# A change to a kernel

A Trainium2 kernel in Tile for eight cores. Each change is traced through the code before it is run; then its result is given, and at the end why.

## The inputs

From the reference program:

~~~python
kernel_name = 'mk_sandwich_d1_jaxref_r4_922294'
~~~

The reference program's inputs, by name, type and shape, before any split over the cores:

~~~text
L0_attn_x: bfloat16 [4, 2048, 256]
L0_attn_w_q: bfloat16 [256, 256]
L0_attn_w_k: bfloat16 [256, 256]
L0_attn_w_v: bfloat16 [256, 256]
L0_attn_w_o: bfloat16 [256, 256]
L0_attn_b_o: bfloat16 [256]
L0_ffn_gate_w: bfloat16 [8, 256]
L0_ffn_gate_b: bfloat16 [8]
L0_ffn_w1: bfloat16 [8, 512, 256]
L0_ffn_b1: bfloat16 [8, 512]
L0_ffn_w3: bfloat16 [8, 512, 256]
L0_ffn_b3: bfloat16 [8, 512]
L0_ffn_w2: bfloat16 [8, 256, 256]
L0_ffn_b2: bfloat16 [8, 256]
L0_ffn_sw1: bfloat16 [512, 256]
L0_ffn_sb1: bfloat16 [512]
L0_ffn_sw3: bfloat16 [512, 256]
L0_ffn_sb3: bfloat16 [512]
L0_ffn_sw2: bfloat16 [256, 256]
L0_ffn_sb2: bfloat16 [256]
~~~

## The kernel

This version passes the check below.

~~~python
from collections import deque
import numpy as np
import concourse.bass as bass
import concourse.tile as tile
from concourse import mybir
from concourse.kernels.custom_comms.mesh import tile_mesh_allgather_device
F32 = mybir.dt.float32
BF = mybir.dt.bfloat16
I32 = mybir.dt.int32
AF = mybir.ActivationFunctionType
OP = mybir.AluOpType
AX = mybir.AxisListType
D = 256
S = 2048
NQ = 1024
NE = 8
BIG = 3.0e38
ALL = [list(range(8))]
def input_shard_spec():
    e = ("core_a", "core_b", "hbm")
    return {
        "L0_attn_x": (("core_a", "core_b"), None, None),
        "L0_ffn_w1": (e, None, None),
        "L0_ffn_w3": (e, None, None),
        "L0_ffn_w2": (e, None, None),
        "L0_ffn_sw1": (e, None),
        "L0_ffn_sw3": (e, None),
        "L0_ffn_sw2": (e, None),
        "L0_ffn_b1": (e, None),
        "L0_ffn_b3": (e, None),
        "L0_ffn_sb1": (e,),
        "L0_ffn_sb3": (e,),
    }
def _key_tok(kt, c):
    p = np.arange(128)
    i = 64 * kt + (p % 64)
    return 2 * i + np.where(p < 64, c, 1 - c)
def _masks():
    m = np.zeros((2, 128, 192), np.float32)
    for c in range(2):
        k = _key_tok(2, c)[:, None]
        t = 2 * (128 + np.arange(64))[None, :] + c
        m[c, :, 0:64] = np.where(k <= t, BIG, 0.0)
        k = _key_tok(1, c)[:, None]
        t = 2 * np.arange(128)[None, :] + c
        m[c, :, 64:192] = np.where((k <= t) | ((k < 196) & (t < 196)), BIG, 0.0)
    return m
def _consts():
    c = np.zeros((128, 133), np.float32)
    c[:, 0:128] = np.eye(128)
    for j in range(4):
        c[32 * j + 16, 129 + j] = 1.0
        c[32 * j + 16, 128] = 1.0
    return c
def kernel(tc, ins, outs):
    nc = tc.nc
    nc_v, nc_s, nc_t, nc_g = nc.vector, nc.scalar, nc.tensor, nc.gpsimd
    x_in = ins["L0_attn_x"]
    out = outs[0]
    pid = nc.partition_id()
    par = pid % 2
    opar = 1 - par
    mask_d = nc.inline_tensor(_masks(), name="mask_c")
    const_d = nc.inline_tensor(_consts(), name="const_c")
    with tc.sbuf_pool(name="w", bufs=1) as wp, tc.sbuf_pool(name="mo", bufs=2) as mp, \
            tc.psum_pool(name="sc", bufs=2) as scp, tc.psum_pool(name="hp", bufs=2) as hp, \
            tc.psum_pool(name="yp", bufs=1) as yp, tc.psum_pool(name="vp", bufs=1) as vp:
        tmpc = tc.sbuf_pool(name="tmp", bufs=1)
        tp = tmpc.__enter__()
        xv = x_in[0].rearrange("(k i two) d -> two i k d", i=64, two=2)
        def load_x(a):
            xk = tp.tile([128, 4, D], BF, name="xk", bufs=4)
            nc.sync.dma_start(xk[0:64], xv[bass.ds(par, 1), :, a:a + 4, :].rearrange("o i k d -> (o i) k d"))
            nc.sync.dma_start(xk[64:128], xv[bass.ds(opar, 1), :, a:a + 4, :].rearrange("o i k d -> (o i) k d"))
            return xk
        cst = wp.tile([128, 133], BF, name="cst")
        nc_g.dma_start(cst[:], const_d[:, :])
        xks = [load_x(0)]
        wn = tp.tile([128, 4, 2, D], BF, name="wn")
        for n, k in ((1, "w_k"), (0, "w_q"), (2, "w_v"), (3, "w_o")):
            nc.scalar.dma_start(wn[:, n], ins["L0_attn_" + k].rearrange("(a p) d -> p a d", p=128))
        en = tp.tile([128, 2, 4, D], BF, name="en")
        bcol = tp.tile([128, 2, 4, 1], BF, name="bcol")
        e2 = tp.tile([128, 2, D], BF, name="e2")
        sn = tp.tile([32, 2, 2, D], BF, name="sn")
        scol = tp.tile([32, 2, 2, 1], BF, name="scol")
        s2 = tp.tile([32, D], BF, name="s2")
        for n in range(2):
            k = ("1", "3")[n]
            ev_ = ins["L0_ffn_w" + k][0].rearrange("(a p two) d -> p two a d", p=128, two=2)
            nc.sync.dma_start(en[:, n].rearrange("p (q a) d -> p q a d", q=2), ev_)
        for n in range(2):
            k = ("1", "3")[n]
            bv_ = ins["L0_ffn_b" + k][0].rearrange("(a p two) -> p two a", p=128, two=2)
            nc.sync.dma_start(bcol[:, n].rearrange("p (q a) o -> p q a o", q=2), bv_[:, :, :, None])
            nc.sync.dma_start(sn[:, n], ins["L0_ffn_sw" + k].rearrange("(p two) d -> p two d", two=2))
            nc.sync.dma_start(scol[:, n], ins["L0_ffn_sb" + k].rearrange("(p two) -> p two", two=2)[:, :, None])
        nc.sync.dma_start(e2[:], ins["L0_ffn_w2"][0].rearrange("(a p) f -> p a f", p=128))
        nc.sync.dma_start(s2[:], ins["L0_ffn_sw2"][:, :])
        for a in (4, 8, 12):
            xks.append(load_x(a))
        xo = wp.tile([128, 8, D], BF, name="xo")
        xq = x_in[0].rearrange("(k i two) d -> two i k d", i=128, two=2)
        nc.sync.dma_start(xo[:], xq[bass.ds(par, 1)].rearrange("o i k d -> (o i) k d"))
        kone = wp.tile([128, 1], F32, name="kone")
        nc_v.tensor_copy(kone[:], cst[:, 128:129])
        msk = wp.tile([128, 192], BF, name="msk")
        nc_g.dma_start(msk[:], mask_d[bass.ds(par, 1), :, :].rearrange("o p f -> (o p) f"))
        ident = cst[:, 0:128]
        sel4 = cst[:, 129:133]
        gn = wp.tile([8, D], BF, name="gn")
        nc_g.dma_start(gn[:], ins["L0_ffn_gate_w"][:, :])
        gb = wp.tile([128, 8], F32, name="gb")
        nc_g.dma_start(gb[:], ins["L0_ffn_gate_b"][None, :].to_broadcast([128, 8]))
        b2n = wp.tile([9, D], BF, name="b2n")
        nc_g.dma_start(b2n[0:8], ins["L0_ffn_b2"][:, :])
        nc_g.dma_start(b2n[8:9], ins["L0_ffn_sb2"][None, :])
        def hb(shape, dt, name):
            return hp.tile(shape, dt, name=name, tag="h")
        def big(shape, dt, name):
            return scp.tile(shape, dt, name=name, tag="sc")
        ev = [0]
        inloop = [False]
        def evac(o, i, bias=None):
            ev[0] += 1
            if ev[0] % 2 == 0:
                if bias is None:
                    nc_s.copy(o, i)
                else:
                    nc_s.activation(o, i, AF.Identity, bias=bias)
            else:
                if bias is None:
                    nc_v.tensor_copy(o, i)
                else:
                    nc_v.tensor_scalar(o, i, bias, None, OP.add)
        def rstd(v, n, tagp):
            y = mp.tile([128, n], F32, name=tagp + "y")
            ve = mp.tile([128, n], F32, name=tagp + "ve")
            t = mp.tile([128, n], F32, name=tagp + "t")
            nc_v.tensor_scalar(ve[:], v, 1e-5, None, OP.add)
            nc_v.tensor_scalar(y[:].bitcast(I32), ve[:].bitcast(I32), -0.5, 1597463007.0, OP.mult, OP.add)
            for _ in range(2):
                nc_v.scalar_tensor_tensor(t[:], y[:], -0.5, y[:], OP.mult, OP.mult)
                nc_v.tensor_tensor(t[:], t[:], ve[:], OP.mult)
                nc_v.scalar_tensor_tensor(y[:], t[:], 1.5, y[:], OP.add, OP.mult)
            return y
        def stats(srcs, tagp):
            n = len(srcs)
            bs = mp.tile([128, n, 6], F32, name=tagp + "bs")
            mv = mp.tile([128, n, 2], F32, name=tagp + "mv")
            for i, s_ in enumerate(srcs):
                nc_v.bn_stats(bs[:, i, :], s_)
                nc_v.bn_aggr(mv[:, i, :], bs[:, i, :])
            return mv, rstd(mv[:, :, 1], n, tagp)
        wqk = tp.tile([128, 2, 2, 512], BF, name="wqk")
        nc_g.memset(wqk[:], 0.0)
        wv = tp.tile([128, 2, D], BF, name="wv")
        wo = wp.tile([128, 4, D], BF, name="wo")
        won = tp.tile([128, 2, 16, 32], BF, name="won")
        nc_g.memset(won[:], 0.0)
        KT = wp.tile([128, 4, S], BF, name="KT")
        QT = wp.tile([128, 4, NQ], BF, name="QT")
        V = wp.tile([128, 16, 16, 32], BF, name="V")
        nc_g.memset(V[:, :, :, 16:32], 0.0)
        nc_g.memset(V[:, :, :, 16:17], 1.0)
        def prep_attn():
            for n in (1, 0, 2):
                ps = big([128, 2, 2, 128], BF, "wtp")
                for dk in range(2):
                    for a in range(2):
                        nc_t.transpose(ps[:, dk, a, :], wn[:, n, a, 128 * dk:128 * dk + 128], ident)
                if n < 2:
                    evac(wqk[:, n].rearrange("p k (h m) -> p k h m", m=32)[:, :, :, 0:16],
                         ps[:].rearrange("p k a (h m) -> p k (a h) m", m=16))
                else:
                    evac(wv[:].rearrange("p a f -> p (a f)"), ps[:].rearrange("p k a f -> p (k a f)"))
        def prep_wo():
            nc_v.tensor_copy(won[:, :, :, 0:16], wn[:, 3].rearrange("p a (h m) -> p a h m", m=16))
            for b in range(2):
                ps = hb([128, 2, 2, 128], BF, "wtp2")
                for g in range(2):
                    for a in range(2):
                        nc_t.transpose(ps[:, g, a, :], won[:, a].rearrange("p h m -> p (h m)")[:, 128 * (2 * b + g):128 * (2 * b + g) + 128], ident)
                evac(wo[:, 2 * b:2 * b + 2].rearrange("p g o -> p (g o)"), ps[:].rearrange("p g a o -> p (g a o)"))
            nc.sync.dma_start(wo[16:17, 0, :], ins["L0_attn_b_o"][None, :])
        def stage(a):
            xk = xks[a]
            mv, rs = stats([xk[:, i, :] for i in range(4)], "l1")
            xl = tp.tile([128, 4, D], BF, name="xl", bufs=2)
            for i in range(4):
                eng = nc_v if a == 0 or i % 2 else nc_g
                eng.tensor_scalar(xl[:, i], xk[:, i], mv[:, i, 0:1], rs[:, i:i + 1], OP.subtract, OP.mult)
            yield
            xT = tp.tile([128, 2, 512], BF, name="xT", bufs=2)
            ps = big([128, 2, 4, 128], BF, "xtp")
            for i in range(4):
                for dk in range(2):
                    nc_t.transpose(ps[:, dk, i, :], xl[:, i, 128 * dk:128 * dk + 128], ident)
            evac(xT[:].rearrange("p k f -> p (k f)"), ps[:].rearrange("p k u f -> p (k u f)"))
            yield
            c0 = 512 * a
            xq_ = [xT[:, dk].rearrange("p (k f) -> p k f", f=128)[:, :, 0:64] for dk in range(2)]
            for g in range(0, 4, 2):
                ps = big([128, 2, 512], F32, "kps")
                for w in range(2):
                    for dk in range(2):
                        nc_t.matmul(ps[:, w], wqk[:, 1, dk, 128 * (g + w):128 * (g + w) + 128], xT[:, dk], start=dk == 0, stop=dk == 1)
                evac(KT[:, g:g + 2, c0:c0 + 512], ps[:], kone[:, 0:1])
                yield
            ps = big([128, 4, 256], F32, "qps")
            for g in range(4):
                for dk in range(2):
                    nc_t.matmul(ps[:, g], wqk[:, 0, dk, 128 * g:128 * g + 128], xq_[dk], start=dk == 0, stop=dk == 1)
            evac(QT[:, :, 256 * a:256 * a + 256], ps[:])
            yield
            ps = big([128, 4, D], F32, "vps")
            for w in range(4):
                for dk in range(2):
                    nc_t.matmul(ps[:, w], xT[:, dk, 128 * w:128 * w + 128], wv[:, dk], start=dk == 0, stop=dk == 1)
            evac(V[:, 4 * a:4 * a + 4, :, 0:16], ps[:].rearrange("p w (h m) -> p w h m", m=16))
            yield
        WC = 2880
        mine = wp.tile([128, WC], BF, name="mine")
        wall = wp.tile([128, 8, WC], BF, name="wall")
        wsh = wp.tile([128, 2, 2, 2, 256], BF, name="wsh")
        gT = wp.tile([128, 2, 8], BF, name="gT")
        def prep_experts():
            ec0 = tp.tile([128, 2, 4], F32, name="ec0")
            nc_v.tensor_copy(ec0[:], en[:, :, :, 0])
            for n in range(2):
                for t in range(4):
                    (nc_g if t % 2 else nc_v).tensor_scalar(en[:, n, t], en[:, n, t], ec0[:, n, t:t + 1], None, OP.subtract)
            nc_v.tensor_copy(en[:, :, :, 0:1], bcol[:])
            sc0 = tp.tile([32, 2, 2], F32, name="sc0")
            nc_v.tensor_copy(sc0[:], sn[:, :, :, 0])
            for n in range(2):
                for q in range(2):
                    nc_g.tensor_scalar(sn[:, n, q], sn[:, n, q], sc0[:, n, q:q + 1], None, OP.subtract)
            nc_v.tensor_copy(sn[:, :, :, 0:1], scol[:])
            yield
            for n in range(2):
                for dk in range(2):
                    ps = hb([128, 4, 128], BF, "etp")
                    for t in range(4):
                        nc_t.transpose(ps[:, t], en[:, n, t, 128 * dk:128 * dk + 128], ident)
                    evac(mine[:, 1024 * n + 512 * dk:1024 * n + 512 * dk + 512], ps[:].rearrange("p t f -> p (t f)"))
                    yield
            ps = hb([128, 2, 2, 128], BF, "etp2")
            for fk in range(2):
                for a in range(2):
                    nc_t.transpose(ps[:, fk, a], e2[:, a, 128 * fk:128 * fk + 128], ident)
            evac(mine[:, 2048:2560], ps[:].rearrange("p k a f -> p (k a f)"))
            yield
            ps = hb([128, 320], BF, "etp3")
            for n in range(2):
                for dk in range(2):
                    for q in range(2):
                        o_ = 128 * n + 64 * dk + 32 * q
                        nc_t.transpose(ps[:, o_:o_ + 32], sn[:, n, q, 128 * dk:128 * dk + 128], ident[0:32, 0:32])
            for fk in range(2):
                nc_t.transpose(ps[:, 256 + 32 * fk:256 + 32 * fk + 32], s2[:, 128 * fk:128 * fk + 128], ident[0:32, 0:32])
            evac(mine[:, 2560:2880], ps[:])
            yield
            tile_mesh_allgather_device(tc, wall[:], mine[:], "R p f -> S p R f", replica_groups=ALL)
        def prep_rest():
            ps = hb([128, 2, 8], BF, "gtp")
            for dk in range(2):
                nc_t.transpose(ps[:, dk], gn[:, 128 * dk:128 * dk + 128], ident[0:8, 0:8])
            nc_v.tensor_copy(gT[:], ps[:])
            for n in range(2):
                for dk in range(2):
                    for q in range(2):
                        o_ = 2560 + 128 * n + 64 * dk + 32 * q
                        nc_g.tensor_copy(wsh[:, n, dk, q].rearrange("p (r f) -> p r f", f=32), wall[:, :, o_:o_ + 32])
        def w13(e, n, dk, par_, half):
            if e < 8:
                o_ = 1024 * n + 512 * dk + 256 * par_ + 128 * half
                return wall[:, e, o_:o_ + 128]
            return wsh[:, n, dk, par_, 128 * half:128 * half + 128]
        def w2(e, fk):
            if e < 8:
                return wall[:, e, 2048 + 256 * fk:2048 + 256 * fk + 256]
            return wall[:, :, 2816 + 32 * fk:2816 + 32 * fk + 32]
        cw_d = nc.dram_tensor("cw_d", [4, 8, 256], BF)
        def post(c, ctx):
            q0, nq, T = 256 * c, 256, 2
            tail = c == 3
            at = hb([128, T, D], F32, "at")
            for t in range(T):
                for hg in range(4):
                    nc_t.matmul(at[:, t], ctx[hg][:, 128 * t:128 * t + 128], wo[:, hg], start=hg == 0, stop=hg == 3)
            mv, rs = stats([at[:, t] for t in range(T)], "l2")
            x1 = mp.tile([128, T, D], F32, name="x1")
            for t in range(T):
                nc_v.tensor_scalar(x1[:, t], at[:, t], mv[:, t, 0:1], rs[:, t:t + 1], OP.subtract, OP.mult)
            yield
            nc_v.tensor_tensor(x1[:], x1[:], xo[:, q0 // 128:q0 // 128 + T], OP.add)
            yield
            mv, rs = stats([x1[:, t] for t in range(T)], "l3")
            xt = mp.tile([128, T, D], BF, name="xt")
            for t in range(T):
                nc_v.tensor_scalar(xt[:, t], x1[:, t], mv[:, t, 0:1], rs[:, t:t + 1], OP.subtract, OP.mult)
            yield
            xtT = mp.tile([128, 2, nq], BF, name="xtT")
            ps = hb([128, 2, T, 128], BF, "xtps")
            for t in range(T):
                for dk in range(2):
                    nc_t.transpose(ps[:, dk, t], xt[:, t, 128 * dk:128 * dk + 128], ident)
            nc_v.tensor_copy(xtT[:].rearrange("p k f -> p (k f)"), ps[:].rearrange("p k t f -> p (k t f)"))
            yield
            lg = hb([128, T, 8], F32, "lg")
            for t in range(T):
                for dk in range(2):
                    nc_t.matmul(lg[:, t], xtT[:, dk, 128 * t:128 * t + 128], gT[:, dk], start=dk == 0, stop=dk == 1)
            nc_g.memset(xtT[0:1, 0, :], 1.0)
            late_ = {}
            moeq.append(moe(c, x1, xtT, late_))
            mx = mp.tile([128, T, 1], F32, name="mx")
            pr = mp.tile([128, T, 8], F32, name="pr")
            bi = mp.tile([128, T, 8], F32, name="bi")
            m8 = mp.tile([128, T, 8], F32, name="m8")
            su = mp.tile([128, T, 1], F32, name="su")
            cwb = mp.tile([128, T, 9], BF, name="cwb")
            nc_g.memset(cwb[:, :, 8:9], 1.0)
            nc_v.tensor_reduce(out=mx[:, :, 0], in_=lg[:], axis=AX.X, op=OP.max)
            nc_v.tensor_tensor(pr[:], lg[:], mx[:].to_broadcast([128, T, 8]), OP.subtract)
            nc_s.activation(pr[:], pr[:], AF.Exp)
            nc_v.tensor_reduce(out=su[:, :, 0], in_=pr[:], axis=AX.X, op=OP.add)
            nc_v.reciprocal(su[:], su[:])
            nc_v.tensor_tensor(pr[:], pr[:], su[:].to_broadcast([128, T, 8]), OP.mult)
            nc_v.tensor_tensor(bi[:], pr[:], gb[:, None, :].to_broadcast([128, T, 8]), OP.add)
            for t in range(T):
                nc_v.max(m8[:, t], bi[:, t])
            nc_v.tensor_tensor(bi[:], bi[:], m8[:, :, 1:2].to_broadcast([128, T, 8]), OP.is_ge)
            nc_v.tensor_tensor(cwb[:, :, 0:8], bi[:], pr[:], OP.mult)
            yield
            cwT = mp.tile([9, nq], BF, name="cwT")
            ps = hb([9, T, 128], BF, "cwt")
            for t in range(T):
                nc_t.transpose(ps[:, t], cwb[:, t], ident)
            nc_v.tensor_copy(cwT[:], ps[:].rearrange("p t f -> p (t f)"))
            cwB = mp.tile([128, 8, nq], BF, name="cwB")
            cwH = mp.tile([8, nq], BF, name="cwH")
            nc_v.tensor_scalar(cwH[:], cwT[0:8, :], 0.5, None, OP.mult)
            nc.sync.dma_start(cw_d[c], cwH[:])
            nc.sync.dma_start(cwB[:], cw_d[c:c + 1].to_broadcast([128, 8, nq]))
            yield
            late_.update(cwT=cwT, cwB=cwB)
        def moe(c, x1, xtT, late_):
            q0, nq, T = 256 * c, 256, 2
            tail = c == 3
            y = yp.tile([128, T, D], F32, name="y", tag="y")
            def down(e, a_, last):
                for t in range(T):
                    for fk in range(2):
                        nc_t.matmul(y[:, t], a_[:, fk, 128 * t:128 * t + 128], w2(e, fk),
                                    start=e == 8 and t == 0 and fk == 0, stop=last and fk == 1 and t == 1)
                    if e == 0:
                        nc_t.matmul(y[:, t], late_["cwT"][:, 128 * t:128 * t + 128], b2n[:], start=False, stop=False)
            P_ = {}
            def front(n, e, half):
                if half == 0:
                    P_[e] = mp.tile([128, 2, 2, nq], BF, name="pe", bufs=3)
                if tail and n % 3:
                    hh = big([128, 2, 2, nq], F32, "hh")
                    h3, h1 = hh[:, 0], hh[:, 1]
                else:
                    h3, h1 = hb([128, 2, nq], F32, "h3")[:], hb([128, 2, nq], F32, "h1")[:]
                for q in range(2):
                    for dk in range(2):
                        nc_t.matmul(h3[:, q], w13(e, 1, dk, q, half), xtT[:, dk], start=dk == 0, stop=dk == 1)
                for q in range(2):
                    for dk in range(2):
                        nc_t.matmul(h1[:, q], w13(e, 0, dk, q, half), xtT[:, dk], start=dk == 0, stop=dk == 1)
                hs = mp.tile([128, 2, nq], BF, name="hs", bufs=3)
                if inloop[0]:
                    nc_v.tensor_copy(hs[:], h3)
                else:
                    nc_s.copy(hs[:], h3)
                nc_v.tensor_tensor(P_[e][:, :, half], h1, hs[:], OP.mult)
            def mid(e):
                pe = P_[e]
                nc_v.tensor_scalar(pe[:], pe[:], 7.0, None, OP.min)
                nc_v.tensor_scalar(pe[:, 1], pe[:, 1], -7.0, 1.0, OP.max, OP.add)
                nc_g.tensor_tensor(pe[:, 1], pe[:, 0], pe[:, 1], OP.mult)
            TH = {}
            def tanh(e):
                TH[e] = mp.tile([128, 2, nq], BF, name="th", bufs=3)
                nc_s.activation(TH[e][:], P_[e][:, 0], AF.Tanh, scale=0.851)
            def gate(e):
                run_hooks()
                while "cwB" not in late_:
                    step(postq)
                th = TH[e]
                if e < 8 and tail:
                    nc_v.scalar_tensor_tensor(th[:], th[:], 1.0, late_["cwB"][:, e:e + 1, :].to_broadcast([128, 2, nq]), OP.add, OP.mult)
                else:
                    nc_v.tensor_scalar(th[:], th[:], 1.0, 0.5 if e == 8 else None, OP.add, OP.mult if e == 8 else OP.bypass)
                    if e < 8:
                        nc_g.tensor_tensor(th[:], th[:], late_["cwB"][:, e:e + 1, :].to_broadcast([128, 2, nq]), OP.mult)
                return th
            def act(e, th):
                aa = mp.tile([128, 2, nq], BF, name="aa", bufs=3)
                nc_v.tensor_tensor(aa[:], th[:], P_[e][:, 1], OP.mult)
                return aa
            order = (8, 0, 1, 2, 3, 4, 5, 6, 7)
            th = None
            dq = []
            for n, e in enumerate(order):
                p = order[n - 1] if n else None
                front(2 * n, e, 0)
                if n:
                    th = gate(p)
                if dq:
                    down(*dq.pop(0), False)
                yield
                front(2 * n + 1, e, 1)
                if n:
                    dq.append((p, act(p, th)))
                mid(e)
                hooks.append((tanh, e))
                yield
            th = gate(7)
            down(*dq.pop(0), False)
            if not tail:
                yield
            aa = act(7, th)
            if not tail:
                yield
            down(7, aa, True)
            mv, rs = stats([y[:, t] for t in range(T)], "l4")
            ln = mp.tile([128, T, D], F32, name="ln", bufs=1)
            for t in range(T):
                nc_v.tensor_scalar(ln[:, t], y[:, t], mv[:, t, 0:1], rs[:, t:t + 1], OP.subtract, OP.mult)
            ot = mp.tile([128, T, D], BF, name="ot", bufs=1)
            (nc_v if tail else nc_g).tensor_tensor(ot[:], ln[:], x1[:], OP.add)
            rx = rxp.tile([128, 8, T, D], BF, name="rx")
            tile_mesh_allgather_device(tc, rx[:], ot[:], "R p t f -> S p R t f", replica_groups=ALL)
            for b in range(4):
                for z in range(2):
                    ov = out[b].rearrange("(k p two) d -> two p k d", p=128, two=2)[z]
                    nc.sync.dma_start(ov[:, T * c:T * c + T], rx[:, 2 * b + z])
            yield
        slots = []
        for c in range(4):
            c0 = len(slots)
            if c == 0:
                slots.append((c, None, [(hg, 2, 128, 128, 128 * hg) for hg in range(4)]))
                slots.append((c, None, [(hg, 3, 192, 64, 64 * hg) for hg in range(4)]))
            for hg in range(4):
                for k in range(2 * c):
                    slots.append((c, hg, [(hg, 2 * k, 0, 256, 0), (hg, 2 * k + 1, 0, 256, 256)]))
                if c == 0:
                    slots.append((c, hg, [(hg, 0, 0, 256, 0), (hg, 1, 0, 256, 256)]))
                else:
                    slots.append((c, hg, [(hg, 4 * c, 0, 256, 256), (hg, 4 * c + 3, 192, 64, 0), (hg, 4 * c + 1, 64, 192, 64)]))
            if c > 0:
                slots.insert(c0 + 2, (c, None, [(hg, 4 * c + 2, 128, 128, 128 * hg) for hg in range(4)]))
        def mtt(ap, m):
            nc_v.tensor_tensor(ap, ap, m, OP.min)
        def mask(P, c, hg, blocks):
            if hg is None:
                w_ = blocks[0][3]
                for b in range(2):
                    v = P[:, b, 0:4 * w_].rearrange("p (g f) -> p g f", f=w_)[:, :, 0:64]
                    mtt(v, msk[:, None, 0:64].to_broadcast([128, 4, 64]))
            elif c == 0:
                mtt(P[:, :, 256:384], msk[:, None, 64:192].to_broadcast([128, 2, 128]))
            elif blocks[0][1] == 4 * c:
                mtt(P[:, :, 256:320], msk[:, None, 0:64].to_broadcast([128, 2, 64]))
                mtt(P[:, :, 0:128].rearrange("p b (g f) -> p b g f", f=64),
                    msk[:, None, None, 0:64].to_broadcast([128, 2, 2, 64]))
        pvt = [None]
        ctxs = {}
        edge = {}
        def pv(c, hg, blocks, Ps):
            todo = [(b_, Ps) for b_ in blocks]
            first = blocks[0][1] == 0
            last = c == 0 or blocks[0][1] == 4 * c
            if first:
                pvt[0] = vp.tile([128, 256], F32, name="pv", tag="pv")
            if last:
                todo += [(b_, P_) for b_, P_ in edge[c] if b_[0] == hg]
            t = pvt[0]
            for n, ((_, kt, lo, w_, off), P_) in enumerate(todo):
                for j in range(4):
                    nc_t.matmul(t[32 * j:32 * j + 32, lo:256], V[:, kt, 4 * hg + j, :], P_[j // 2][:, j % 2, off:off + w_],
                                start=kt == 0, stop=last and n == len(todo) - 1)
            if last:
                cs = mp.tile([128, 256], BF, name="cs", bufs=6)
                nc_v.tensor_copy(cs[:], t[:])
                late.setdefault(c, []).append(cs)
                if hg == 3:
                    postq.append(after(c, late[c] if c < 3 else late[c][3:]))
                elif c == 3 and hg == 2:
                    postq.append(norm(c, late[c][0:3], 2))
        def norm(c, css, pairs):
            n = len(css)
            st_ = hb([128, 4, 2, 4], F32, "st")
            for k, cs in enumerate(css):
                for t in range(2):
                    nc_t.matmul(st_[:, k, t], cs[:, 128 * t:128 * t + 128], sel4, start=True, stop=True)
            rt = mp.tile([128, 4, 2, 4, 1], F32, name="rt")
            nc_v.reciprocal(rt[:, 0:n, :, :, 0], st_[:, 0:n])
            rx_ = mp.tile([128, 4, 2, 128], BF, name="rx_", bufs=1)
            (nc_g if n > 1 else nc_v).tensor_copy(rx_[:, 0:n].rearrange("p k t (j m) -> p (k t j) m", m=32),
                                                  rt[:, 0:n].rearrange("p k t j o -> p (k t j) o").to_broadcast([128, 8 * n, 32]))
            yield
            for k0 in range(0, n, 2):
                m = min(2, n - k0)
                sb = hb([128, 2, 256], F32, "sb")
                for k in range(m):
                    for t in range(2):
                        nc_t.matmul(sb[:, k, 128 * t:128 * t + 128], rx_[:, k0 + k, t], ident, start=True, stop=True)
                for k in range(m):
                    cn = mp.tile([128, 256], BF, name=f"cn{len(ctxs.setdefault(c, []))}")
                    nc_v.tensor_tensor(cn[:], css[k0 + k][:], sb[:, k], OP.mult)
                    ctxs[c].append(cn)
                yield
        def after(c, css):
            yield from norm(c, css, 2)
            yield from post(c, ctxs[c])
        late = {}
        hooks = []
        def run_hooks():
            while hooks:
                f, e = hooks.pop(0)
                f(e)
        postq, moeq = deque(), deque()
        def step(q, n=1):
            while n > 0 and q:
                if next(q[0], StopIteration) is StopIteration:
                    q.popleft()
                else:
                    n -= 1
            return n
        prep_attn()
        for _ in stage(0):
            pass
        xp = prep_experts()
        next(xp)
        for a in range(1, 4):
            for _ in stage(a):
                next(xp, None)
        for _ in xp:
            pass
        prep_wo()
        tmpc.__exit__(None, None, None)
        ppc = tc.sbuf_pool(name="pp", bufs=8, reuse_waits="tile")
        ppool = ppc.__enter__()
        rxc = tc.sbuf_pool(name="rx", bufs=2, reuse_waits="tile")
        rxp = rxc.__enter__()
        inloop[0] = True
        man = tc.manual_schedule(engines={mybir.EngineType.PE, mybir.EngineType.DVE, mybir.EngineType.Activation})
        man.__enter__()
        pend = []
        cur = -1
        masks = []
        for i, (c, hg, blocks) in enumerate(slots):
            if c != cur:
                cur = c
                if c == 1:
                    prep_rest()
            Ps = []
            wid = sum(b_[3] for b_ in blocks)
            for h2 in range(2):
                sc = big([128, 2, 512], F32, "sc")
                P = ppool.tile([128, 2, 512], BF, name="P" if hg is not None else "PL", bufs=8 if hg is not None else 4)
                Ps.append(P)
                for g, kt, lo, w_, off in blocks:
                    for b in range(2):
                        j = 2 * h2 + b
                        nc_t.matmul(sc[:, b, off:off + w_], KT[32 * j:32 * j + 32, g, 128 * kt:128 * kt + 128],
                                    QT[32 * j:32 * j + 32, g, 256 * c + lo:256 * c + 256], start=True, stop=True)
                nc_s.activation(P[:, :, 0:wid], sc[:, :, 0:wid], AF.Exp, scale=0.25)
                if h2 == 0:
                    run_hooks()
            if len(pend) >= 2:
                pv(*pend.pop(0))
            if hg is None:
                edge.setdefault(c, []).extend((b_, Ps) for b_ in blocks)
            else:
                pend.append((c, hg, blocks, Ps))
            for m_ in masks:
                mask(*m_)
            masks = [(P, c, hg, blocks) for P in Ps]
            busy = bool(moeq)
            step(moeq)
            if postq and (i % 2 or not busy):
                step(postq)
        inloop[0] = False
        for m_ in masks:
            mask(*m_)
        for p_ in pend:
            pv(*p_)
            step(postq)
            step(moeq)
        while postq:
            step(postq)
            step(moeq)
        step(moeq, 1000)
        man.__exit__(None, None, None)
        rxc.__exit__(None, None, None)
        ppc.__exit__(None, None, None)
~~~

## The check

Each version is built for the chip and then run in the instruction-level simulator with its race detector on. The run must end, and the outputs must be finite and agree with the reference within bounds. A version can fail by a data race, a semaphore race, a deadlock, NaN or inf, wrong values, a read of memory that it has not written, or a refusal by the build. The simulator fills memory that was never written with NaN and refuses most reads of bytes that still belong to an earlier tile. Tile gives a tile its slot at its first write; tiles of one tag take their slots in the order in which the code first writes them, while other ready work may be reordered; a deadlock over slots is found when the kernel is built.

## Change 1, to the kernel above

~~~diff
--- before.py
+++ after.py
@@ -15,6 +15,7 @@
 NQ = 1024
 NE = 8
 BIG = 3.0e38
+QK_LIMIT = 57600.0
 ALL = [list(range(8))]
 def input_shard_spec():
     e = ("core_a", "core_b", "hbm")
@@ -45,12 +46,22 @@
         t = 2 * np.arange(128)[None, :] + c
         m[c, :, 64:192] = np.where((k <= t) | ((k < 196) & (t < 196)), BIG, 0.0)
     return m
+def _amasks():
+    m = np.zeros((2, 2, 2, 128, 512), np.float32)
+    for c in range(2):
+        k = np.concatenate([_key_tok(kt, c) for kt in range(4)])[None, :]
+        for t in range(2):
+            q = 2 * (128 * t + np.arange(128))[:, None] + c
+            m[c, 0, t] = np.where((k <= q) | ((k < 196) & (q < 196)), 0.0, -1e30)
+            m[c, 1, t] = np.where(k <= q, 0.0, -1e30)
+    return m
 def _consts():
-    c = np.zeros((128, 133), np.float32)
+    c = np.zeros((128, 137), np.float32)
     c[:, 0:128] = np.eye(128)
     for j in range(4):
         c[32 * j + 16, 129 + j] = 1.0
         c[32 * j + 16, 128] = 1.0
+        c[32 * j:32 * j + 16, 133 + j] = 1.0
     return c
 def kernel(tc, ins, outs):
     nc = tc.nc
@@ -61,6 +72,7 @@
     par = pid % 2
     opar = 1 - par
     mask_d = nc.inline_tensor(_masks(), name="mask_c")
+    amask_d = nc.inline_tensor(_amasks(), name="amask_c")
     const_d = nc.inline_tensor(_consts(), name="const_c")
     with tc.sbuf_pool(name="w", bufs=1) as wp, tc.sbuf_pool(name="mo", bufs=2) as mp, \
             tc.psum_pool(name="sc", bufs=2) as scp, tc.psum_pool(name="hp", bufs=2) as hp, \
@@ -73,7 +85,7 @@
             nc.sync.dma_start(xk[0:64], xv[bass.ds(par, 1), :, a:a + 4, :].rearrange("o i k d -> (o i) k d"))
             nc.sync.dma_start(xk[64:128], xv[bass.ds(opar, 1), :, a:a + 4, :].rearrange("o i k d -> (o i) k d"))
             return xk
-        cst = wp.tile([128, 133], BF, name="cst")
+        cst = wp.tile([128, 137], BF, name="cst")
         nc_g.dma_start(cst[:], const_d[:, :])
         xks = [load_x(0)]
         wn = tp.tile([128, 4, 2, D], BF, name="wn")
@@ -108,6 +120,7 @@
         nc_g.dma_start(msk[:], mask_d[bass.ds(par, 1), :, :].rearrange("o p f -> (o p) f"))
         ident = cst[:, 0:128]
         sel4 = cst[:, 129:133]
+        blk4 = cst[:, 133:137]
         gn = wp.tile([8, D], BF, name="gn")
         nc_g.dma_start(gn[:], ins["L0_ffn_gate_w"][:, :])
         gb = wp.tile([128, 8], F32, name="gb")
@@ -219,6 +232,71 @@
                     nc_t.matmul(ps[:, w], xT[:, dk, 128 * w:128 * w + 128], wv[:, dk], start=dk == 0, stop=dk == 1)
             evac(V[:, 4 * a:4 * a + 4, :, 0:16], ps[:].rearrange("p w (h m) -> p w h m", m=16))
             yield
+        kq = wp.tile([128, 4, 2, 16], F32, name="kq")
+        ones = wp.tile([16, 1], BF, name="ones")
+        nc_v.memset(ones[:], 1.0)
+        flags = wp.tile([1, 2], I32, name="flags")
+        def norms(a):
+            sq = tp.tile([128, 4, 768], BF, name="sq")
+            k_, q_ = KT[:, :, 512 * a:512 * a + 512], QT[:, :, 256 * a:256 * a + 256]
+            nc_g.tensor_tensor(sq[:, :, 0:512], k_, k_, OP.mult)
+            nc_g.tensor_tensor(sq[:, :, 512:768], q_, q_, OP.mult)
+            yield
+            ps = hb([128, 6, 16], F32, "nrm")
+            for t in range(6):
+                for g in range(4):
+                    nc_t.matmul(ps[:, t, 4 * g:4 * g + 4], sq[:, g, 128 * t:128 * t + 128], blk4, start=True, stop=True)
+            nc_v.tensor_reduce(out=kq[:, a, 0], in_=ps[:, 0:4].rearrange("p t h -> p h t"), axis=AX.X, op=OP.max)
+            nc_v.tensor_reduce(out=kq[:, a, 1], in_=ps[:, 4:6].rearrange("p t h -> p h t"), axis=AX.X, op=OP.max)
+        def unsafe(n, a):
+            kb = mp.tile([128, 2, 16], BF, name="kb")
+            nc_v.tensor_reduce(out=kb[:], in_=kq[:, 0:a].rearrange("p a n h -> p n h a"), axis=AX.X, op=OP.max)
+            ps = hb([16, 2, 128], BF, "kbt")
+            for k in range(2):
+                nc_t.transpose(ps[:, k], kb[:, k], ident)
+            km = mp.tile([16, 2], F32, name="km")
+            nc_v.tensor_reduce(out=km[:], in_=ps[:], axis=AX.X, op=OP.max)
+            kf = mp.tile([16, 1], BF, name="kf")
+            nc_v.tensor_tensor(km[:, 0:1], km[:, 0:1], km[:, 1:2], OP.mult)
+            nc_v.tensor_scalar(kf[:], km[:, 0:1], QK_LIMIT, None, OP.is_gt)
+            ps = hb([1, 1], F32, "kfs")
+            nc_t.matmul(ps[:], kf[:], ones[:], start=True, stop=True)
+            nc_v.tensor_copy(flags[:, n:n + 1], ps[:])
+        def subtract_max(chunks):
+            fb = rxp.tile([128, 8, 2, D], BF, name="rx")
+            fb = fb[:].rearrange("p a b d -> p (a b d)")
+            am, src_, nb = fb[:, 0:512], fb[:, 512:1536].rearrange("p (b f) -> p b f", b=2), fb[:, 1536:2048].rearrange("p (g f) -> p g f", g=4)
+            for c in chunks:
+                for t in range(2):
+                    q0 = 256 * c + 128 * t
+                    nc_g.dma_start(am, amask_d[bass.ds(par, 1), min(c, 1), t].rearrange("o p f -> (o p) f"))
+                    mm = mp.tile([128, 16, 4], F32, name="mm", bufs=1)
+                    for g in range(4):
+                        for h2 in range(2):
+                            for s_ in range(c + 1):
+                                sc = big([128, 2, 512], F32, "sc")
+                                for b in range(2):
+                                    j = 2 * h2 + b
+                                    nc_t.matmul(sc[:, b], QT[32 * j:32 * j + 32, g, q0:q0 + 128],
+                                                KT[32 * j:32 * j + 32, g, 512 * s_:512 * s_ + 512], start=True, stop=True)
+                                src = sc[:]
+                                if s_ == c:
+                                    src = src_
+                                    nc_v.tensor_tensor(src, sc[:], am[:, None, :].to_broadcast([128, 2, 512]), OP.add)
+                                h = 4 * g + 2 * h2
+                                nc_v.tensor_reduce(out=mm[:, h:h + 2, s_], in_=src, axis=AX.X, op=OP.max)
+                    nx = mp.tile([128, 16, 1], F32, name="nx", bufs=1)
+                    nc_v.tensor_reduce(out=nx[:, :, 0], in_=mm[:, :, 0:c + 1], axis=AX.X, op=OP.max, negate=True)
+                    nc_v.memset(nb, 0.0)
+                    nc_v.tensor_copy(nb.rearrange("p g (j m) -> p (g j) m", m=32)[:, :, 16:17], nx[:])
+                    ps = hb([128, 4, 128], BF, "nbt")
+                    for g in range(4):
+                        nc_t.transpose(ps[:, g], nb[:, g], ident)
+                    nc_v.tensor_tensor(QT[:, :, q0:q0 + 128], QT[:, :, q0:q0 + 128], ps[:], OP.add)
+        def guard(n, chunks):
+            v = nc.values_load(flags[0:1, n:n + 1], min_val=0, max_val=16)
+            with tc.If(v > 0):
+                subtract_max(chunks)
         WC = 2880
         mine = wp.tile([128, WC], BF, name="mine")
         wall = wp.tile([128, 8, WC], BF, name="wall")
@@ -537,13 +615,22 @@
         prep_attn()
         for _ in stage(0):
             pass
+        nq_ = norms(0)
+        next(nq_)
         xp = prep_experts()
         next(xp)
         for a in range(1, 4):
             for _ in stage(a):
                 next(xp, None)
+            next(nq_, None)
+            if a == 1:
+                unsafe(0, 1)
+            nq_ = norms(a)
+            next(nq_)
         for _ in xp:
             pass
+        next(nq_, None)
+        unsafe(1, 4)
         prep_wo()
         tmpc.__exit__(None, None, None)
         ppc = tc.sbuf_pool(name="pp", bufs=8, reuse_waits="tile")
@@ -551,6 +638,7 @@
         rxc = tc.sbuf_pool(name="rx", bufs=2, reuse_waits="tile")
         rxp = rxc.__enter__()
         inloop[0] = True
+        guard(0, (0,))
         man = tc.manual_schedule(engines={mybir.EngineType.PE, mybir.EngineType.DVE, mybir.EngineType.Activation})
         man.__enter__()
         pend = []
@@ -560,6 +648,10 @@
             if c != cur:
                 cur = c
                 if c == 1:
+                    man.__exit__(None, None, None)
+                    guard(1, (1, 2, 3))
+                    man = tc.manual_schedule(engines={mybir.EngineType.PE, mybir.EngineType.DVE, mybir.EngineType.Activation})
+                    man.__enter__()
                     prep_rest()
             Ps = []
             wid = sum(b_[3] for b_ in blocks)
~~~

### Trace

1. Hunks in order.
 - `QK_LIMIT = 57600.0` is a constant.
 - `_amasks()` gives [2,2,2,128,512]. `_consts` widens from 133 to 137 columns.
 - `amask_d` is a DRAM constant. `cst` becomes [128,137], with `blk4 = cst[:, 133:137]`.
 - `kq`, `ones`, `flags` are new in `wp`. `norms` adds `sq` (pool `tmp`) and PSUM tag `h`.
 - `unsafe` adds `kb`, `km`, `kf` in `mp` and two `h` tiles. `subtract_max` uses tags `rx`, `sc`, `h`, plus `mm` and `nx`, and rewrites `QT`.
 - `guard` is a register load and a `tc.If`.
 - The driver calls `norms` after each stage, `unsafe` twice, and `guard` before the loop and at `c == 1`, where the manual schedule is closed and reopened.

2. Constants. Rows 32j..32j+15 of column 133+j hold 1.0, and row 32j+16 is 0 there. `sel4` stays at 129:133 and column 128 is unchanged. The DMA copies all 137 columns of a [128,137] source, so `blk4` is written before it is read.

3. Space is summed because several tiles are added.
 - `w`: about 105.3 kB, of which KT 16384, V 16384, wall 46080, QT 8192, mine 5760, and new kq 512.
 - `mo`: about 48.2 kB, of which new tiles are under 600 bytes.
 - First phase: `tmp` is about 41.5 kB with `sq` at 4·768·2 = 6144. The total is about 195 kB.
 - Second phase: P 16384 + PL 8192 + rx 16384 gives about 194.5 kB.
 - The limit is about 208 KiB, or 213 kB. More than 15 kB stays free for the gather's own scratch, and `sq` is the only sizeable growth.

4. PSUM. `sc` holds 2 slots of 4 KiB, `hp` 2 of one bank, `y` and `pv` one each: 8 banks. New `h` tiles are nrm 6·16·4 = 384 B, kbt 512 B, kfs 4 B and nbt 1024 B. All fit one bank and leave the slot size alone.

5. When are `kq` columns written? `next(nq_)` after stage 0 issues `sq` for a=0.
 - Trip a=1: after stage 1, `next(nq_, None)` finishes norms(0) and writes `kq[:, 0]`; `unsafe(0, 1)` reads `kq[:, 0:1]`; norms(1) then starts.
 - Trip a=2 writes `kq[:, 1]`, and trip a=3 writes `kq[:, 2]`.
 - After the loop the last `next` writes `kq[:, 3]`, then `unsafe(1, 4)` reads 0:4.
 
 Every read column has an earlier writer. `sq` has one slot, and its readers are issued before the next writer.

6. `norms` arithmetic. Both `sq` products are GpSimd on SBUF operands, hence legal. The matmul has lhsT [128,128] and rhs [128,4], writing 4 columns at 4g. All 24 matmuls have `start=True` in one bank. Does clearing the bits hurt? The Trainium skill's PSUM page says only bits are cleared and data stay, and no group here accumulates afterwards. Each group is one matmul, so the earlier columns survive.

7. `unsafe`. The reduce over `p n h a` gives [128,2,16]. The transposes give [16,128] each, then km is [16,2], the product is per head, `kf` is 0 or 1 in bf16, and a K=16 matmul with `ones` sums it to [1,1]. Two reductions end in bf16 or read bf16; both are max, which accumulates no sum. `tensor_copy` converts the count 0..16 to I32, within `max_val=16`. `flags` columns 0 and 1 are both written before their loads. The bound |q||k| > 240 means a scaled score above 60, and exp(60) is finite, so leaving scores alone below the limit is sound.

8. `subtract_max` shapes. `fb` has 4096 elements: am 0:512, src_ 512:1536, nb 1536:2048, disjoint. The mask DMA casts fp32 to bf16 from GpSimd, the engine the skill's DMA page requires for a cast. Matmul operands at partitions 32j have K=32. Row tiles for b=0 and b=1 write `sc[:, 0]` and `sc[:, 1]`, 2 KiB each, so two different banks: no row-tile collision.

9. First trip, c=0, t=0: s_ is 0 only and masked. For g=0, h2=0, mm[:, 0:2, 0] is written; by g=3, h2=1, mm[:, 14:16, 0]. `nx` reads `mm[:, :, 0:1]`, all written. Middle trip, c=2: s_=0,1 reduce `sc` directly, s_=2 uses `src_`, and 0:3 is read. Last, c=3: 0:4 is read. No unwritten `mm` entry is consumed.

10. Does the maximum land in the right row? `nb` is zeroed, then column 32j+16 of each g takes head 4g+j, matching h = 4g+2h2+b. The transpose puts -max at partition 32j+16. KT is 1.0 there through `kone`, while the `wqk` columns there are zero, so QT was 0. The score becomes q·k - max, under the existing scale 0.25. The addition has one PSUM and one SBUF input, which VectorE permits. Softmax is invariant, and the ratio with V's ones column still divides it out. bf16 rounding of max shifts numerator and denominator alike.

11. Mask semantics. For c≥1 the diagonal block uses relative tokens 0..511 with `k <= q`; chunk 0 adds the 196 prefix, as `_masks` does. Later 512-key blocks are excluded by the range of s_. They agree.

12. Is QT altered after scores have used it? `guard(0)` precedes the slot loop and touches only columns 0:256. `guard(1)` runs before the first c=1 score and touches 256:1024. Chunk-0 scores are already issued and read other columns.

13. What is live at `guard(1)`? Six c=0 slots have run. `pend` holds hg2 and hg3, and hg0 and hg1 have finished their `pv` tile. No `postq` entry exists, because it is added at hg == 3. So no `h`, `y` or `pv` tile spans the branch, and both `sc` slots hold consumed scores. The pending `P` tiles use another tag. Could the `If` starve for a slot? `rx` has 2 slots: guard(0) takes one, guard(1) the next, and neither is held past its block, before any `moe` allocates one.

14. Ordering over a skipped branch: the waits inside the `If` are generated by Tile, which owns all semaphores and treats the block as a unit. No hand-written increment or wait is added. Other cores may take different branches, but no collective sits inside the block.

15. Weighing. No added read lacks a writer, no operand breaks an engine rule, and space and banks fit. The riskiest access is the rewrite of QT inside the second `If`, between two manual-schedule regions. It is closed by `guard(1, (1, 2, 3))` standing before `prep_rest()` and every c=1 score, with q0 starting at 256. What remains open is only how the builder handles the branch amid reused slots. The forecast is that the version passes.

Verdict before the run: it passes the check (chance of passing: 75 in 100).

### Result

The version passed the check.

## Why change 1 passed

A near version deadlocked:

~~~text
concourse.bass_interp.DeadlockException: Deadlock detected!
Tile cwb_4212 (needed by I-4213, InstMemset from kernel.py::401) is waiting for a slot of tag 'cwb' (without tag= or offset=, a tile's tag is its name) of pool 'mo' (bufs=2); all of that tag's slots are held by cwb_2159, cwb_3231.
Tile am_1026 (needed by I-1025, BassTileConditionalBlock from kernel.py::297) is waiting for a slot of tag 'P' of pool 'pp' (bufs=8); only 4 of that tag's slots are held (by P_941, P_948, P_976, P_983), but this control-flow block can't start until as many are free as its body uses.
If the tiles on a line above must be live at the same time, raise bufs= for their tag or give some of them another tag.
[cut]
~~~

From that version to this one:

~~~diff
--- before.py
+++ after.py
@@ -264,9 +264,11 @@
             nc_v.tensor_copy(flags[:, n:n + 1], ps[:])
         def subtract_max(chunks):
+            fb = rxp.tile([128, 8, 2, D], BF, name="rx")
+            fb = fb[:].rearrange("p a b d -> p (a b d)")
+            am, src_, nb = fb[:, 0:512], fb[:, 512:1536].rearrange("p (b f) -> p b f", b=2), fb[:, 1536:2048].rearrange("p (g f) -> p g f", g=4)
             for c in chunks:
                 for t in range(2):
                     q0 = 256 * c + 128 * t
-                    am = ppool.tile([128, 512], BF, name="am", tag="P", bufs=8)
-                    nc_g.dma_start(am[:], amask_d[bass.ds(par, 1), min(c, 1), t].rearrange("o p f -> (o p) f"))
+                    nc_g.dma_start(am, amask_d[bass.ds(par, 1), min(c, 1), t].rearrange("o p f -> (o p) f"))
                     mm = mp.tile([128, 16, 4], F32, name="mm", bufs=1)
                     for g in range(4):
@@ -278,15 +280,14 @@
                                     nc_t.matmul(sc[:, b], QT[32 * j:32 * j + 32, g, q0:q0 + 128],
                                                 KT[32 * j:32 * j + 32, g, 512 * s_:512 * s_ + 512], start=True, stop=True)
-                                src = sc
+                                src = sc[:]
                                 if s_ == c:
-                                    src = ppool.tile([128, 2, 512], BF, name="msc", tag="P", bufs=8)
-                                    nc_v.tensor_tensor(src[:], sc[:], am[:, None, :].to_broadcast([128, 2, 512]), OP.add)
+                                    src = src_
+                                    nc_v.tensor_tensor(src, sc[:], am[:, None, :].to_broadcast([128, 2, 512]), OP.add)
                                 h = 4 * g + 2 * h2
-                                nc_v.tensor_reduce(out=mm[:, h:h + 2, s_], in_=src[:], axis=AX.X, op=OP.max)
+                                nc_v.tensor_reduce(out=mm[:, h:h + 2, s_], in_=src, axis=AX.X, op=OP.max)
                     nx = mp.tile([128, 16, 1], F32, name="nx", bufs=1)
                     nc_v.tensor_reduce(out=nx[:, :, 0], in_=mm[:, :, 0:c + 1], axis=AX.X, op=OP.max, negate=True)
-                    nb = ppool.tile([128, 4, 128], BF, name="nb", tag="P", bufs=8)
-                    nc_v.memset(nb[:], 0.0)
-                    nc_v.tensor_copy(nb[:].rearrange("p g (j m) -> p (g j) m", m=32)[:, :, 16:17], nx[:])
+                    nc_v.memset(nb, 0.0)
+                    nc_v.tensor_copy(nb.rearrange("p g (j m) -> p (g j) m", m=32)[:, :, 16:17], nx[:])
                     ps = hb([128, 4, 128], BF, "nbt")
                     for g in range(4):
~~~

The change could most easily have broken at `guard(1, (1, 2, 3))`, which stands while chunk 0 is still unfinished. Two `pend` entries, for hg 2 and hg 3, each keep two `P` tiles. Their `pv` calls come only after the block in the code.

The deciding rule comes from the message: a control-flow block "can't start until as many are free as its body uses". The near version took `am`, `msc` and `nb` from `ppool` with `tag="P", bufs=8`. Over chunks 1 to 3 that is 6 passes of 1 + 8 + 1 tiles, which goes round all 8 slots. The message shows 4 held, by P_941, P_948, P_976 and P_983, which matches the two pending entries. The block waits for slots whose release stands behind it. The `cwb` line is likely a consequence.

Here one `fb = rxp.tile([128, 8, 2, D], BF, name="rx")` serves the whole body and is carved into `am`, `src_` and `nb`. The body then takes one of two `rx` slots, and no `moe` has been created yet: `postq` gets its first entry only from `pv` of hg 3. `sc` and `h` tiles from before the block all have their readers before it too. Which arm the test's data took is not shown.

On a chip. No chip run of this version is shown, and a pass in the simulator leaves that open.

The trace in hindsight. The forecast was right. Step 13 decided it: it counted six slots, found hg2 and hg3 in `pend`, noted "The pending P tiles use another tag", and checked that `rx` is free at both guards. It did not know that a block needs as many slots free at the start as its body's new tiles take, but its count satisfies that rule. One clause of step 7 is loose: |q||k| only bounds the score, and its two maxima may come from different tokens, so passing 240 does not mean that a scaled score is above 60; what the step needs, that below the limit none is, holds up to bf16 rounding. The totals recount: `w` 105312 bytes, `mo` 48172, `tmp` 41544, second phase 194444. Step 14 rested on Tile's general handling of blocks, and step 15 left "how the builder handles the branch amid reused slots" open; the pass settles that for the build. It does not settle the taken arm's arithmetic, since which arm ran is not shown.

To carry over. When an `If` is placed in the middle of a software pipeline, list the tiles whose last reader stands after it, and check per tag that the free slots cover those that the body's new tiles take.
